# A change to a kernel

A Trainium2 kernel in raw Bass. Each change is traced through the code before it is run; then its result is given, and at the end why.

## The inputs

The reference program's inputs, by name, type and shape:

~~~text
x: float32 [2048, 256]
adj: float32 [2048, 2048]
L0_gnn_weight: float32 [256, 256]
L0_gnn_bias: float32 [256]
L0_gnn_node_w: float32 [256, 1]
L0_gnn_edge_w: float32 [256, 256]
L1_gnn_W_sa: float32 [256, 256]
L1_gnn_a_sa: float32 [1, 512]
L1_gnn_W_gcnb: float32 [256, 256]
L1_gnn_b_gcnb: float32 [256]
L1_gnn_Wa: float32 [1, 512]
L1_gnn_ba: float32 [1]
L1_gnn_Wb: float32 [1, 512]
L1_gnn_bb: float32 [1]
L2_gnn_weight: float32 [256, 256]
L3_gnn_W1: float32 [256, 512]
L3_gnn_b1: float32 [512]
L3_gnn_W2: float32 [512, 512]
L3_gnn_b2: float32 [512]
L3_gnn_W3: float32 [512, 256]
L3_gnn_b3: float32 [256]
~~~

## The kernel

This version passes the check below. Parts that the changes do not touch are left out, as marked.

~~~python
from contextlib import ExitStack
import numpy as np
import concourse.bass as bass
from concourse import mybir
F32 = mybir.dt.float32
F32R = mybir.dt.float32r
BF16 = mybir.dt.bfloat16
F16 = mybir.dt.float16
ALU = mybir.AluOpType
ACT = mybir.ActivationFunctionType
AX_X = mybir.AxisListType.X
RMAX = bass.bass_isa.ReduceOp.max
RADD = bass.bass_isa.ReduceOp.add
HI, LO = 0, 1
class Chain:
    def __init__(self, eng, sem):
        self.eng, self.sem, self.base, self.n = eng, sem, 0, 0
    def link(self, ins):
        ins.then_inc(self.sem, 1)
        self.n += 1
        self.eng.wait_ge(self.sem, self.base + self.n)
# ... lines 22 to 34 left out
def build(nc, x_in, adj_in, w0_in, b0_in, node_in, edge_in, wsa_in, asa_in, wg_in, bg_in,
          wa_in, ba_in, wb_in, bb_in, wl2_in, W1_in, b1_in, W2_in, b2_in, W3_in, b3_in, out):
    N, D = x_in.shape
    HID = W1_in.shape[1]
    P = 128
    T = N // P
    KD = D // P
    KH = HID // P
    CB = 512
    B = N // CB
    TB = CB // P
# ... lines 46 to 50 left out
    XS = 2048.0
    TOP = 16384.0
    RE = 6
    DEEP = RE // 2
    AB = 4
    PAIRS = T // 2
    G_BANK = (6, 7, 4, 5)
    AGG_TILES = (4, 3, 3, 2, 2, 2)
    AHEAD = 3
    P0 = [(what, b, f) for what, b in (("turn", 0), ("turn", 1), ("h", 0), ("turn", 2), ("h", 1), ("turn", 3), ("h", 2),
                                       ("h", 3)) for f in range(KD)]
# ... lines 62 to 68 stand in the diff
    def vec_row(v):
        return v.rearrange("(a n) -> a n", a=1).to_broadcast([P, v.shape[0]])
    ctx = ExitStack()
    with ctx:
        def sb(stack, name, shape, dt=F32):
            return stack.enter_context(nc.sbuf_tensor(name, shape, dt))
        def pair(stack, name, shape, dt=F32R):
            return [sb(stack, name + n, shape, dt) for n in ("_hi", "_lo")]
        def sem(name):
            return ctx.enter_context(nc.semaphore(name))
        before = ExitStack()
        sb(before, "first_block", [P, T, CB], BF16)
# ... lines 81 to 83 left out
        adjT = sb(ctx, "adjT", [P, B, T, CB], BF16)
        x = sb(ctx, "x", [P, T, D])
        before = ExitStack()
        adjb = sb(before, "adjb", [P, AB, N], BF16)
        before.close()
        x16 = sb(ctx, "x16", [P, 2, T, D], F16)
# ... lines 90 to 105 left out
        gw = sb(ctx, "gw", [P, 5])
        ex = sb(ctx, "ex", [P, T, 4])
        vj = sb(ctx, "vj", [P, T, 1])
# ... lines 109 to 111 left out
        def in_room(first, *shape):
            flat = room[:, first:first + int(np.prod(shape))]
# ... lines 114 to 118 left out
        w16 = in_room(KD * (2 * D + 6), KD * (D + 4)).bitcast(F16).rearrange("p (a k n) -> p a k n", a=2, k=KD)
# ... lines 120 to 154 left out
        xT16 = sb(pre1, "xT16", [P, KEPT, GROUP], F16)
        pre1.close()
        agg = pair(lay123, "agg", [P, KD, CB])
        lay1 = ExitStack()
        H = pair(lay1, "H", [P, T, D + 2])
        slrow = sb(lay1, "slrow", [P, N])
# ... lines 161 to 163 left out
        nb = sb(main1, "nb", [P, 2, CB], BF16)
        tm = sb(main1, "tm", [P, RE, CB])
        es = pair(main1, "es", [P, RE, CB])
# ... lines 167 to 173 left out
        hf = sb(lay23, "hf", [P, 2, CB])
        hh = pair(lay23, "hh", [P, KH, CB])
# ... lines 176 to 193 left out
        ps = ctx.enter_context(nc.psum_tensor("ps", [P, 8, CB], F32))
        def bank(n, cols=CB):
            return ps[:, n, 0:cols]
        def bank16(n):
            return ps[:, n, :].bitcast(F16)
        def turned16(t, part, k):
            q = (t % 2 * 2 + part) * KD + k
            return xT16[:, t // 2 % KEPT, q * P:(q + 1) * P]
        def adj(b, jt):
            return adjT[:, bass.ds(b, 1), jt, :].rearrange("p a c -> p (a c)")
        def g16(t, part, c0=0, cols=HID):
            return G[:, t, :].bitcast(F16)[:, part * HID + c0:part * HID + c0 + cols]
        f16 = x16[:, :, :, :].rearrange("p a t d -> p (a t d)").rearrange("p (t c) -> p t c", t=T)
        x_landed = [sem(f"x_landed{c}") for c in range(B)]
        we_landed, we_ready = sem("we_landed"), sem("we_ready")
        w0_landed, adj_landed = sem("w0_landed"), [sem(f"adj_landed{k}") for k in range(AB)]
# ... lines 210 to 219 left out
        adjT_landed = [sem(f"adjT_landed{k}") for k in range(AB)]
        fill_ready, exp_done = sem("fill_ready"), sem("exp_done")
        p_hi, p_lo, sup_hi, sup_lo = sem("p_hi"), sem("p_lo"), sem("sup_hi"), sem("sup_lo")
        PT_landed = [sem(f"PT_landed{part}") for part in (HI, LO)]
        pv_mm, pv_read, xb_ready, xb_used = sem("pv_mm"), sem("pv_read"), sem("xb_ready"), sem("xb_used")
        y_normed = sem("y_normed")
        var_ready, rstd_ready = sem("var_ready"), sem("rstd_ready")
        turns = sem("turns")
        act_own, dve_own, pool_own = sem("act_own"), sem("dve_own"), sem("pool_own")
        l1_done, l2_done = sem("l1_done"), sem("l2_done")
        h1_done, h2_done = sem("h1_done"), sem("h2_done")
        conv_hi, conv_lo = sem("conv_hi"), sem("conv_lo")
# ... lines 232 to 237 stand in the diff
        g_mm, g_ev, gate_tanh, gate_ready = sem("g_mm"), sem("g_ev"), sem("gate_tanh"), sem("gate_ready")
        gated_ready, z_ready, sig_ready = sem("gated_ready"), sem("z_ready"), sem("sig_ready")
        dinv_ready, dsc_ready = sem("dinv_ready"), sem("dsc_ready")
        o2_mm, relu_ready, y2_ready = sem("o2_mm"), sem("relu_ready"), sem("y2_ready")
        h_mm, h_f, h_lo = sem("h_mm"), sem("h_f"), sem("h_lo")
# ... lines 243 to 250 left out
        def _(sp):
# ... lines 252 to 267 left out
            def turn_adj(t):
                sp.wait_ge(adj_landed[t % AB], 16 * (t // AB + 1))
# ... lines 270 to 273 left out
                sp.dma_start_transpose(adjT[:, t // TB, :, t % TB * P:(t % TB + 1) * P], adjb[:, t % AB, :]) \
                    .then_inc(adjT_landed[t % AB], 16)
# ... lines 276 to 279 left out
            for t in range(AB):
                turn_adj(t)
            for t in range(T):
                turn_p(t, HI)
                turn_p(t, LO)
                if t + AB < T:
                    turn_adj(t + AB)
            sp.wait_ge(xb_ready, T)
            sp.dma_start(brow[:, :], vec_row(bg_in)).then_inc(bias1_landed, 16)
            sp.wait_ge(H_ready, 2)
# ... lines 290 to 299 left out
            with sp.Fori(0, T // 2) as i:
                for u in range(2):
                    sp.wait_ge(y_normed, 3 * T + 2 * i + u + 1)
# ... lines 303 to 306 left out
        def _(pool):
# ... lines 308 to 324 left out
            def load_adj(t):
                if t >= AB:
                    pool.wait_ge(adjT_landed[t % AB], 16 * (t // AB))
                    pool.wait_ge(fill_ready, t - AB + 1)
                nc.gpsimd.dma_start(adjb[:, t % AB, :], adj_in[t * P:(t + 1) * P, :]).then_inc(adj_landed[t % AB], 16)
# ... lines 330 to 332 left out
            for t in range(AB + 2):
# ... lines 334 to 337 left out
            nc.gpsimd.partition_all_reduce(g1[:, 1:2], g1[:, 0:1], P, RMAX).then_inc(gmax_ready, 1)
            pool.wait_ge(node_exp, 1)
            nc.gpsimd.partition_all_reduce(nst[:, 4:5], nst[:, 3:4], P, RADD).then_inc(node_sum, 1)
            for t in range(AB + 2, 2 * AB):
                load_adj(t)
# ... lines 343 to 352 stand in the diff
                norm_factor(t, t % 2)
                if t + 2 < T:
                    bias_x(t + 2, t % 2)
                if t + 2 * AB < T:
                    load_adj(t + 2 * AB)
# ... lines 358 to 370 stand in the diff
            nc.gpsimd.tensor_tensor(dinv[:, :], dinv[:, :], mhalf[:, :], ALU.pow).then_inc(dinv_ready, 1)
            with pool.Fori(0, B) as b:
                own.enter(b, TB)
                for k in range(TB):
                    norm_factor(T + b * TB + k, k % 2)
            own.leave(B)
            pool.drain().then_inc(l1_done, 1)
# ... lines 378 to 391 left out
            nc.gpsimd.tensor_tensor(W3s[LO][:, :, :], W3f[:, :, :], W3s[HI][:, :, :].bitcast(F32), ALU.subtract) \
# ... lines 393 to 407 left out
        def _(pe):
            mm = nc.tensor.matmul
            def project(to, s, cols, w, width, tiles=None):
                tiles = tiles or range(KD)
                for k in tiles:
                    for a, b in ((HI, HI), (HI, LO), (LO, HI)):
                        ins = mm(to, s[a][:, k, cols], w[b][:, k, 0:width],
                                 start=(k == 0 and (a, b) == (HI, HI)),
                                 stop=(k == tiles[-1] and a == LO))
                return ins
            pe.wait_ge(const_ready, 3)
            def group0(n):
                if n >= 4:
                    pe.wait_ge(p0_lo, n - 3)
                to = 4 + n % 4
                if n < P0_SUP:
                    what, b, f = P0[n]
                    if what == "turn":
                        pe.wait_ge(x_landed[b], 16)
                        for k in range(TB):
                            ins = nc.tensor.transpose(ps[:, to, k * P:(k + 1) * P],
                                                      x[:, b * TB + k, f * P:(f + 1) * P], ident[:, :])
                    else:
                        pe.wait_ge(we_ready, 1)
                        pe.wait_ge(p0_lo, P0.index(("turn", b, KD - 1)) + 1)
                        for k in range(KD):
                            for p, q in ((HI, HI), (HI, LO), (LO, HI)):
                                ins = mm(bank(to), wes[p][:, k, f * P:(f + 1) * P], xT0[q][:, k, b * CB:(b + 1) * CB],
                                         start=(k == 0 and (p, q) == (HI, HI)), stop=(k == KD - 1 and p == LO))
                else:
                    t = n - P0_SUP
                    pe.wait_ge(w_ready, 1)
                    ins = project(bank(to, D + 2), xT0, slice(t * P, (t + 1) * P), w0s, D + 2)
                ins.then_inc(p0_mm, 1)
            def scores(t):
                if t == 0:
                    pe.wait_ge(p0_lo, P0_SUP)
                for c in range(B):
                    if c % 2 == 0:
                        wait_from(pe, e_read, 2 * (t - 1) + c // 2 + 1)
                    for k in range(KD):
                        for p, q in ((HI, HI), (HI, LO), (LO, HI)):
                            ins = mm(bank(c), hT[p][:, k, t * P:(t + 1) * P], hT[q][:, k, c * CB:(c + 1) * CB],
                                     start=(k == 0 and (p, q) == (HI, HI)), stop=(k == KD - 1 and p == LO))
                    if c % 2:
                        ins.then_inc(e_mm, 1)
            def weighted(t):
                u = t % 2
                wait_from(pe, pv_read, t - 1)
                for part in (HI, LO):
                    pe.wait_ge(PT_landed[part], 16 * (t + 1))
                for jt in range(T):
                    ins = mm(bank(6 + u), PT(HI, u)[:, jt, :], sup[:, jt, :], start=(jt == 0), stop=False,
                             skip_group_check=True)
                    ins = mm(bank(6 + u, D), PT(LO, u)[:, jt, :], sup[:, jt, 0:D], start=False, stop=(jt == T - 1),
                             skip_group_check=True)
                ins.then_inc(pv_mm, 1)
# ... lines 465 to 469 left out
            scores(1)
            pe.wait_ge(p0_lo, P0_GROUPS)
            for t in range(2, T):
                scores(t)
                if t == 2:
# ... lines 475 to 525 stand in the diff
                        wait_from(pe, agg_lo, (layer * B + b) * KD + f - 1)
                    if f == 0 and isinstance(b, int) and b == 0:
                        pe.wait_ge(conv_lo, layer * T + jt + 1)
                    for part in (HI, LO):
                        ins = mm(bank(4 + f), x16[:, part, jt, f * P:(f + 1) * P],
                                 adj(b, jt), start=(jt == 0 and part == HI),
                                 stop=(jt == T - 1 and part == LO))
                    if diag and jt == 0:
                        if isinstance(b, int) and b == 0:
                            pe.wait_ge(conv_lo, layer * T + TB)
                        for k in range(TB):
                            for part in (HI, LO):
                                mm(ps[:, 4 + f, k * P:(k + 1) * P],
                                   tile(x16[:, part, :, f * P:(f + 1) * P], b * TB + k),
                                   identb[:, :], start=False, stop=False, skip_group_check=True)
                    if jt == T - 1:
# ... lines 542 to 547 stand in the diff
                    for k in range(TB):
                        if jt == 0 and b:
                            pe.wait_ge(z_ready, (b - 1) * TB + k + 1)
                        for p, q in ((HI, HI), (HI, LO), (LO, HI)):
                            ins = mm(bank(k, D + 2), es[p][:, (b * T + jt) % RE, k * P:(k + 1) * P], H[q][:, jt, :],
                                     start=(jt == 0 and (p, q) == (HI, HI)), stop=(jt == T - 1 and p == LO))
                ins.then_inc(e_used, 1)
            def neighbours(b):
                pe.wait_ge(agg_lo, (b + 1) * KD)
# ... lines 557 to 582 stand in the diff
            def out2(b):
                pe.wait_ge(w_ready, 3)
                for k in range(TB):
                    if k == 0:
                        pe.wait_ge(agg_lo, (B + b + 1) * KD)
                    pe.wait_ge(relu_ready, TB + (b - 1) * TB + k + 1)
                    project(bank(k, D), agg, slice(k * P, (k + 1) * P), wls, D).then_inc(o2_mm, 1)
            for jt in range(T):
                for f in range(KD):
                    aggregate_tiles(1, 0, f, (jt,), diag=True)
# ... lines 593 to 598 left out
            def hidden1(b):
                pe.wait_ge(agg_lo, (2 * B + b + 1) * KD)
                for o in range(KH):
                    pe.wait_ge(h_f, 2 + b * KH + o - 1)
                    for k in range(KD):
                        for p, q in ((HI, HI), (HI, LO), (LO, HI)):
                            ins = mm(bank(o % 2), W1s[p][:, k, o * P:(o + 1) * P], agg[q][:, k, :],
                                     start=(k == 0 and (p, q) == (HI, HI)), stop=(k == KD - 1 and p == LO))
                    ins.then_inc(h_mm, 1)
            def rows(b, ws, width):
                for k in range(TB):
                    n = b * TB + k
                    pe.wait_ge(r_copied, 2 + n - 1)
                    for o in range(KH):
                        if k == 0:
                            pe.wait_ge(h_lo, 2 + b * KH + o + 1)
                        for p, q in ((HI, HI), (HI, LO), (LO, HI)):
                            ins = mm(bank(2 + k % 2, width), hh[p][:, o, k * P:(k + 1) * P], ws[q][:, o, :],
                                     start=(o == 0 and (p, q) == (HI, HI)), stop=(o == KH - 1 and p == LO))
                    ins.then_inc(r_mm, 1)
            for jt in range(T):
                for f in range(KD):
                    aggregate_tiles(2, 0, f, (jt,))
# ... lines 622 to 630 left out
            def hidden2(b, o):
                pe.wait_ge(h_f, 2 + (B + b - 1) * KH + o + 1)
                for jt in range(T):
                    for part in (HI, LO):
                        ins = mm(bank(4 + o), g16(jt, part, o * P, P), adj(b, jt),
                                 start=(jt == 0 and part == HI), stop=(jt == T - 1 and part == LO))
                ins.then_inc(h_mm, 1)
            for jt in range(T):
                pe.wait_ge(c3_lo, jt + 1)
                for o in range(KH):
                    for part in (HI, LO):
                        ins = mm(bank(4 + o), g16(jt, part, o * P, P), adj(0, jt),
                                 start=(jt == 0 and part == HI), stop=(jt == T - 1 and part == LO))
                    if jt == T - 1:
                        ins.then_inc(h_mm, 1)
# ... lines 646 to 653 left out
            def out3(b, k):
                t, u = TB * b + k, k % 2
                wait_from(pe, o3_read, t - 1)
                for jt in range(T):
                    if isinstance(t, int) and t == 0:
                        pe.wait_ge(c3_lo, T + jt + 1)
                    ins = mm(bank(u), adjT[:, bass.ds(b, 1), jt, k * P:(k + 1) * P].rearrange("p a c -> p (a c)"), f16[:, jt, :], start=(jt == 0),
                             stop=(jt == T - 1))
                ins.then_inc(o3_mm, 1)
# ... lines 663 to 668 left out
        def _(act):
# ... lines 670 to 672 left out
            run = nc.scalar.activation
            def group0(n):
                act.wait_ge(p0_mm, n + 1)
                if n < P0_SUP:
                    what, b, f = P0[n]
                    to = (xT0 if what == "turn" else hT)[HI][:, f, b * CB:(b + 1) * CB]
                    run(to, bank(4 + n % 4), ACT.Copy).then_inc(p0_hi, 1)
                else:
                    run(supf[:, n - P0_SUP, :], bank(4 + n % 4, D), ACT.Copy).then_inc(p0_hi, 1)
            def make_fill(t):
                act.wait_ge(adj_landed[t % AB], 16 * (t // AB + 1))
                if t >= 2:
                    act.wait_ge(e_read, 2 * (t - 1))
                run(fill[:, t % 2, :], adjb[:, t % AB, :], ACT.Copy, scale=BIG, bias=-BIG,
                    accum_out=deg[:, t:t + 1]).then_inc(fill_ready, 1)
            def exp_row(t):
                act.wait_ge(e_maxed, t + 1)
                run(em[:, t % 2, :], em[:, t % 2, :], ACT.Exp, bias=negm[:, t:t + 1], accum_out=Z[:, t:t + 1]) \
                    .then_inc(exp_done, 1)
            def p_high(t):
                wait_from(act, PT_landed[HI], 16 * t)
                act.wait_ge(exp_done, t + 1)
                for h in range(2):
                    cols = slice(h * HALF, (h + 1) * HALF)
                    run(ph[:, cols], em[:, t % 2, cols], ACT.Copy, scale=TOP).then_inc(p_hi, 1)
# ... lines 698 to 706 left out
            make_fill(1)
            for n in range(P0_SUP + 6, P0_GROUPS):
                group0(n)
            act.wait_ge(node_neg, 1)
            run(nl[:, :], nl[:, :], ACT.Exp, bias=nst[:, 2:3], accum_out=nst[:, 3:4]).then_inc(node_exp, 1)
            act.wait_ge(scale_ready, 1)
# ... lines 713 to 718 stand in the diff
            make_fill(3)
            for t in range(2, T):
                exp_row(t)
# ... lines 722 to 750 stand in the diff
            def edge_exp(b, pair):
                n, s = b * PAIRS + pair, slice(2 * (b * PAIRS + pair) % RE, 2 * (b * PAIRS + pair) % RE + 2)
                act.wait_ge(tm_ready, 2 * (n + 1))
                wait_from(act, e_used, n + 1 - DEEP)
                own.link(run(es[HI][:, s, :], tm[:, s, :], ACT.Exp, scale=SLOPE - 1.0))
                run(tm[:, s, :], tm[:, s, :], ACT.Exp, scale=SLOPE - 1.0).then_inc(ef_ready, 1)
            def gates(b):
                act.wait_ge(g_ev, (b + 1) * TB)
                run(gate[:, :, :], gate[:, :, :], ACT.Tanh, scale=0.5).then_inc(gate_tanh, 1)
            def gated(b):
                act.wait_ge(gate_ready, b + 1)
                for k in range(TB):
                    run(g4[:, k, :], g4[:, k, :], ACT.Copy, scale=gate[:, k, 1:2]).then_inc(gated_ready, 1)
            def sigmoid(b, k):
                m = b * TB + k
                act.wait_ge(z_ready, m + 1)
                own.link(run(z[:, k, :], z[:, k, :], ACT.Tanh, scale=0.5))
                act.wait_ge(y_normed, T + m - 1)
                run(y[:, k % 2, :], z[:, k, :], ACT.Copy, scale=0.5, bias=0.5).then_inc(sig_ready, 1)
            def block1(b):
                for pair in range(DEEP, PAIRS):
                    if b and pair - DEEP < TB:
                        sigmoid(b - 1, pair - DEEP)
                    edge_exp(b, pair)
                    if pair == 6:
                        for f in range(KD):
                            agg_high(0, b, f)
                gates(b)
                if b < B - 1:
                    edge_exp(b + 1, 0)
                gated(b)
# ... lines 782 to 791 stand in the diff
            for b in range(B):
                block1(b)
            def conv_high(layer, t, scale):
                if t >= T - TB:
                    act.wait_ge(y_normed, layer * T + t + 1)
                run(x16[:, HI, t, :], x[:, t, :], ACT.Copy, scale=scale).then_inc(conv_hi, 1)
            act.wait_ge(agg_mm, B * KD)
            act.wait_ge(dsc_ready, 1)
            for t in range(T):
                if t >= 4 and t % 2 == 0 and t // 2 - 2 < TB:
                    sigmoid(B - 1, t // 2 - 2)
                conv_high(1, t, dsc[:, t:t + 1])
            act.drain().then_inc(l1_done, 1)
            def relu2(b, tiles=range(TB)):
                for k in tiles:
# ... lines 807 to 809 left out
                    run(xb[:, k % 2, :], bank(k, D), ACT.Relu, scale=dinv[:, bass.ds(n, 1)]).then_inc(relu_ready, 1)
# ... lines 811 to 817 left out
            for k in range(TB):
                relu2(B - 1, (k,))
                for t in range(3 * k, 3 * k + 3):
                    conv_high(2, t, XS)
            for t in range(T - TB, T):
                conv_high(2, t, XS)
            act.wait_ge(wh_landed, 80)
            for f, s in ((W1f[:, :, :], W1s), (W2f, W2s)):
                run(s[HI][:, :, :], f, ACT.Copy).then_inc(wp_hi, 1)
# ... lines 827 to 829 left out
            def hidden(b, o, frm, bias, scale):
                n = b * KH + o
                act.wait_ge(h_mm, n + 1)
                run(hh[HI][:, o, :], bank(frm), ACT.Relu, bias=bias[:, o:o + 1], scale=scale)
                act.wait_ge(h_lo, 2 + n - 1)
                run(hf[:, o % 2, :], bank(frm), ACT.Relu, bias=bias[:, o:o + 1], scale=scale).then_inc(h_f, 1)
            def rows(b, to, first, width):
                for k in range(TB):
                    act.wait_ge(r_mm, b * TB + k + 1)
                    run(tile(to, b * TB + k + first), bank(2 + k % 2, width), ACT.Copy).then_inc(r_copied, 1)
# ... lines 840 to 852 left out
            for t in range(T):
                wait_from(act, c3_lo, t - AHEAD + 1)
                run(g16(t, HI), G[:, t + AHEAD, :], ACT.Copy, scale=g1[:, 2:3]).then_inc(c3_hi, 1)
# ... lines 856 to 865 left out
            for t in range(T):
                run(f16[:, t, 0:D], F[:, t, :], ACT.Copy, scale=g1[:, 2:3]).then_inc(c3_hi, 1)
        @block.vector
        def _(dve):
# ... lines 870 to 872 left out
            tt, stt, ts = nc.vector.tensor_tensor, nc.vector.scalar_tensor_tensor, nc.vector.tensor_scalar
            def split(full, parts):
                own.link(nc.vector.tensor_copy(parts[HI][:, :, :], full))
                own.link(tt(parts[LO][:, :, :], full, parts[HI][:, :, :].bitcast(F32), ALU.subtract))
            def low(to, frm, high):
                return tt(to, frm, high.bitcast(F32), ALU.subtract)
            def normed(m, u, to):
                dve.wait_ge(rstd_ready, m + 1)
                ts(to, y[:, u, :], mv[:, u, 0:1], rstd[:, u, 1:2], ALU.subtract, ALU.mult).then_inc(y_normed, 1)
            def y_free(m):
                dve.wait_ge(y_normed, m - 1)
# ... lines 884 to 889 left out
            low(wes[LO][:, :, :], we[:, :, :], wes[HI][:, :, :]).then_inc(we_ready, 1)
            for n, (what, b, f) in enumerate(P0):
                if n == P0_SUP - 2:
# ... lines 893 to 895 left out
                    low(w0s[LO][:, :, :], w0x[:, :, :], w0s[HI][:, :, :]).then_inc(w_ready, 1)
                dve.wait_ge(p0_hi, n + 1)
                parts, cols = (xT0 if what == "turn" else hT), slice(b * CB, (b + 1) * CB)
                low(parts[LO][:, f, cols], bank(4 + n % 4), parts[HI][:, f, cols]).then_inc(p0_lo, 1)
            def scale_of(n):
                dve.wait_ge(gmax_ready, n)
                own.link(ts(g1[:, 3:4], g1[:, 1:2], 1e-30, 1.0 / TOP, ALU.max, ALU.mult))
                nc.vector.reciprocal(g1[:, 2:3], g1[:, 3:4]).then_inc(scale_ready, 1)
            def masked_max(t, u, h):
                dve.wait_ge(e_mm, 2 * t + h + 1)
                pause(dve, turns)
                banks = ps[:, 2 * h:2 * h + 2, :].rearrange("p a b -> p (a b)")
                cols = slice(h * HALF, (h + 1) * HALF)
                nc.vector.tensor_tensor_reduce(out=em[:, u, cols], in0=banks, in1=fill[:, t % 2, cols], scale=1.0,
                                               scalar=-3.0e38, op0=ALU.add, op1=ALU.max,
                                               accum_out=mx[:, u, h:h + 1]).then_inc(e_read, 1)
            def p_low(t, u):
                wait_from(dve, PT_landed[LO], 16 * t)
                for h in range(2):
                    dve.wait_ge(p_hi, 2 * t + h + 1)
                    cols = slice(h * HALF, (h + 1) * HALF)
                    stt(pl[:, cols], em[:, u, cols], TOP, ph[:, cols], ALU.mult, ALU.subtract).then_inc(p_lo, 1)
            def final0(t, u):
                dve.wait_ge(exp_done, t + 1)
                own.link(ts(rowf[:, u, 0:1], negm[:, t:t + 1], BIG / 2, nl[:, t:t + 1], ALU.is_lt, ALU.mult))
                own.link(nc.vector.reciprocal(rowf[:, u, 1:2], Z[:, t:t + 1]))
                own.link(tt(rowf[:, u, 2:3], rowf[:, u, 0:1], rowf[:, u, 1:2], ALU.mult))
                dve.wait_ge(pv_mm, t + 1)
                dve.wait_ge(xb_ready, t + 1)
                stt(y[:, u, :], bank(6 + u, D), rowf[:, u, 2:3], xb[:, u, :], ALU.mult, ALU.add).then_inc(xb_used, 1)
                dve.wait_ge(xb_used, t + 1)
                stt(y[:, u, :], ps[:, 6 + u, D:2 * D], rowf[:, u, 2:3], y[:, u, :], ALU.mult, ALU.add) \
# ... lines 928 to 936 stand in the diff
            def weight_products():
                dve.wait_ge(wt1_landed, 7 * 16)
                for k in range(KD):
                    for g, c in ((0, D), (1, 0)):
                        own.link(nc.vector.tensor_tensor_reduce(
                            out=scr, in0=wsx[:, k, 0:D], in1=arow[:, c:c + D], scale=1.0, scalar=0.0,
                            op0=ALU.mult, op1=ALU.add, accum_out=wsx[:, k, D + g:D + g + 1]))
                nc.vector.tensor_reduce(gw[:, 0:1], wsx.rearrange("p a b -> p (a b)"), AX_X, ALU.max,
                                        apply_absolute_value=True).then_inc(wsmax_ready, 1)
            def weight_parts():
                dve.wait_ge(wsmax_all, 1)
                own.link(ts(gw[:, 3:4], gw[:, 1:2], 1e-30, 1.0 / TOP, ALU.max, ALU.mult))
                own.link(nc.vector.reciprocal(gw[:, 2:3], gw[:, 3:4]))
                own.link(ts(gw[:, 3:4], gw[:, 3:4], 1.0 / XS, None, ALU.mult))
                own.link(ts(gw[:, 4:5], gw[:, 3:4], -SLOPE, None, ALU.mult))
                own.link(ts(w16[:, HI, :, :], wsx, gw[:, 2:3], None, ALU.mult))
                stt(w16[:, LO, :, :], wsx, gw[:, 2:3], w16[:, HI, :, :], ALU.mult, ALU.subtract) \
# ... lines 954 to 974 stand in the diff
            maxima(0, 0)
            for t in range(T):
                n = P0_SUP + t
                dve.wait_ge(p0_hi, n + 1)
                own.link(nc.vector.tensor_copy(nl[:, t:t + 1], ps[:, 4 + n % 4, D:D + 1]))
                nc.vector.tensor_reduce(smax[:, t:t + 1], bank(4 + n % 4, D), AX_X, ALU.max,
# ... lines 981 to 986 left out
            ts(nst[:, 2:3], nst[:, 1:2], -1.0, None, ALU.mult).then_inc(node_neg, 1)
            scale_of(1)
            maxima(1, 1)
            for c in range(TB):
                part0 = slice(c * T // TB, (c + 1) * T // TB)
                dve.wait_ge(sup_hi, c + 1)
                stt(sup[:, part0, D:2 * D], supf[:, part0, :], g1[:, 2:3], sup[:, part0, 0:D], ALU.mult, ALU.subtract) \
# ... lines 994 to 997 left out
            own.link(ts(nst[:, 3:4], nst[:, 3:4], g1[:, 3:4], 1.0 / TOP, ALU.mult, ALU.mult))
            own.link(ts(nl[:, :], nl[:, :], nst[:, 3:4], None, ALU.mult))
            for t in range(2, T):
                round0(t)
                if t == 4:
# ... lines 1003 to 1030 stand in the diff
                dve.wait_ge(bias1_landed, 48)
                own.link(tt(ex[:, :, 2:4], ex[:, :, 2:4], bab[:, :, :].to_broadcast([P, T, 2]), ALU.add))
                dve.sem_inc(ex_ready, 1)
                dve.wait_ge(dinv_ready, 1)
                ts(dsc[:, :], dinv[:, :], XS, None, ALU.mult).then_inc(dsc_ready, 1)
                dve.wait_ge(w_exp, 1)
                own.link(ts(wi[:, :], wi[:, :], EPS, None, ALU.mult))
            def agg_low(layer, b, f):
                dve.wait_ge(agg_hi, (layer * B + b) * KD + f + 1)
                stt(agg[LO][:, f, :], bank(4 + f), 1.0 / XS, agg[HI][:, f, :].bitcast(F32),
                    ALU.mult, ALU.subtract).then_inc(agg_lo, 1)
            def edge_scores(b, pair):
                j0 = 2 * pair
                own.link(ts(nb[:, :, :], adjT[:, bass.ds(b, 1), j0:j0 + 2, :].rearrange("p a j c -> p (a j) c"), -1.0, -FAR, ALU.add, ALU.mult))
                wait_from(dve, es_lo, b * PAIRS + pair + 1 - DEEP)
                for jt in (j0, j0 + 1):
                    stt(tm[:, (b * T + jt) % RE, :], slrow[:, b * CB:(b + 1) * CB], ex[:, jt, 0:1], nb[:, jt % 2, :],
                        ALU.add, ALU.max).then_inc(tm_ready, 1)
                dve.wait_ge(tm_ready, 2 * (b * PAIRS + pair + 1))
            def edge_low(b, pair):
                n, s = b * PAIRS + pair, slice(2 * (b * PAIRS + pair) % RE, 2 * (b * PAIRS + pair) % RE + 2)
                dve.wait_ge(ef_ready, n + 1)
                wait_from(dve, e_used, n + 1 - DEEP)
                low(es[LO][:, s, :], tm[:, s, :], es[HI][:, s, :]).then_inc(es_lo, 1)
            def neighbours(b):
                for k in range(TB):
# ... lines 1057 to 1059 left out
                    own.link(tt(g4[:, k, :], bank(G_BANK[k], D), brow[:, :], ALU.add))
                    tt(gate[:, k, :], ps[:, G_BANK[k], D:D + 2], tile(ex, n)[:, 2:4], ALU.add).then_inc(g_ev, 1)
            def make_gates(b):
                dve.wait_ge(gate_tanh, b + 1)
                ts(gate[:, :, :], gate[:, :, :], 0.5, 0.5, ALU.mult, ALU.add).then_inc(gate_ready, 1)
            def joined(b):
                dve.wait_ge(e_used, (b + 1) * PAIRS)
                own.link(tt(rz[:, :], ps[:, 0:TB, D:D + 1].rearrange("p a b -> p (a b)"),
# ... lines 1068 to 1070 left out
                own.link(stt(rz[:, :], rz[:, :], gw[:, 3:4], gate[:, :, 0], ALU.mult, ALU.mult))
                for k in range(TB):
                    n = b * TB + k
                    dve.wait_ge(gated_ready, n + 1)
                    stt(z[:, k, :], bank(k, D), rz[:, k:k + 1], g4[:, k, :], ALU.mult, ALU.add) \
# ... lines 1076 to 1086 left out
            def block1(b):
                last = b == B - 1
# ... lines 1089 to 1098 left out
                if not last:
                    edge_scores(b + 1, 0)
                make_gates(b)
                if last:
# ... lines 1103 to 1107 left out
                if not last:
                    edge_scores(b + 1, 1)
                    edge_low(b + 1, 1)
                    edge_scores(b + 1, 2)
            def conv_low(layer, t, scale):
                dve.wait_ge(conv_hi, layer * T + t + 1)
                stt(x16[:, LO, t, :], x[:, t, :], scale, x16[:, HI, t, :], ALU.mult, ALU.subtract) \
# ... lines 1115 to 1123 stand in the diff
            gate_parts()
            dve.wait_ge(sl_read, B)
            for b in range(B):
                block1(b)
            for k in range(TB):
                conv_low(1, 4 + 2 * k, dsc[:, 4 + 2 * k:5 + 2 * k])
# ... lines 1130 to 1137 left out
            low(wls[LO][:, :, :], wlf[:, :, :], wls[HI][:, :, :]).then_inc(w_ready, 1)
            def block2(b, between=lambda k: None):
                for k in range(TB):
# ... lines 1141 to 1148 left out
                    between(k)
# ... lines 1150 to 1159 left out
            block2(B - 1, lambda k: [conv_low(2, t, XS) for t in range(3 * k, 3 * k + 3)])
            for t in range(T - TB, T):
                conv_low(2, t, XS)
            for n, (f, s) in enumerate(((W1f[:, :, :], W1s), (W2f, W2s))):
                dve.wait_ge(wp_hi, n + 1)
                low(s[LO][:, :, :], f, s[HI][:, :, :]).then_inc(wp_ready, 1)
            dve.drain().then_inc(l2_done, 1)
            dve.wait_ge(l2_done, 4)
            def hidden_low(b):
                for o in range(KH):
                    dve.wait_ge(h_f, 2 + b * KH + o + 1)
                    low(hh[LO][:, o, :], hf[:, o % 2, :], hh[HI][:, o, :]).then_inc(h_lo, 1)
            def rows_max(b, of, ahead, first=0):
                for k in range(TB):
                    n = b * TB + k
                    dve.wait_ge(r_copied, 2 + n + 1)
                    nc.vector.tensor_reduce(gm[:, bass.ds(n - first, 1)], tile(of, n - first + ahead), AX_X,
# ... lines 1177 to 1192 left out
            for t in range(T):
                dve.wait_ge(c3_hi, t + 1)
                stt(g16(t, LO), G[:, t + AHEAD, :], g1[:, 2:3], g16(t, HI), ALU.mult, ALU.subtract) \
# ... lines 1196 to 1204 left out
            for t in range(T):
                dve.wait_ge(c3_hi, T + t + 1)
                stt(f16[:, t, D:2 * D], F[:, t, :], g1[:, 2:3], f16[:, t, 0:D], ALU.mult, ALU.subtract) \
                    .then_inc(c3_lo, 1)
            def final3(t, u):
# ... lines 1210 to 1212 left out
                stt(y[:, u, :], bank(u, D), g1[:, 3:4], xb[:, u, :], ALU.mult, ALU.add).then_inc(xb_used, 1)
                dve.wait_ge(xb_used, T + t + 1)
                stt(y[:, u, :], ps[:, u, D:2 * D], g1[:, 3:4], y[:, u, :], ALU.mult, ALU.add).then_inc(o3_read, 1)
# ... lines 1216 to 1250 left out
~~~

## The check

Each version is built for the chip and then run in the instruction-level simulator with its race detector on. The run must end, and the outputs must be finite and agree with the reference within bounds. A version can fail by a data race, a semaphore race, a deadlock, NaN or inf, wrong values, a read of memory that it has not written, or a refusal by the build. The simulator fills memory that was never written with NaN and refuses most reads of bytes that still belong to an earlier tile.

## Change 1, to the kernel above

~~~diff
--- before.py
+++ after.py
@@ -62,7 +62,10 @@
     P0_SUP = len(P0)
     P0_GROUPS = P0_SUP + T
     TURNS, GROUP, KEPT = T // 2, 4 * KD * P, 3
-    AGG_FIRST = (8, 2, 2, 2, 1, 1)
+    CONV_ROUND = {T - 2: (range(0, 3), range(3, 5)), T - 1: (range(5, 8), range(8, 10))}
+    TURN_BANK = (4, 5, 6, 6, 6, 7, 6, 6)
+    AGG_EARLY = 8
+    AGG_FIRST = (2, 2, 1, 1, 1, 1)
     assert HID == CB and N == 2 * 8 * P
     def w_tiles(w):
         return w.rearrange("(k p) n -> p k n", p=P)
@@ -232,6 +235,7 @@
         agg_mm, agg_hi, agg_lo = sem("agg_mm"), sem("agg_hi"), sem("agg_lo")
         wsmax_ready, wsmax_all, w16_ready = sem("wsmax_ready"), sem("wsmax_all"), sem("w16_ready")
         t16_mm, t16_read, sl_mm, sl_read = sem("t16_mm"), sem("t16_read"), sem("sl_mm"), sem("sl_read")
+        ex_made = sem("ex_made")
         p1_mm, p1_hi, p1_lo, ex_ready = sem("p1_mm"), sem("p1_hi"), sem("p1_lo"), sem("ex_ready")
         w_exp, H_ready = sem("w_exp"), sem("H_ready")
         tm_ready, ef_ready, es_lo, e_used = sem("tm_ready"), sem("ef_ready"), sem("es_lo"), sem("e_used")
@@ -343,10 +347,6 @@
             bias_x(0, 0)
             bias_x(1, 1)
             def conv_high(t):
-                if t == 0:
-                    pool.wait_ge(fill_ready, T)
-                    for k in range(AB):
-                        pool.wait_ge(adjT_landed[k], 16 * (T // AB))
                 pool.wait_ge(y_normed, t + 1)
                 nc.gpsimd.tensor_scalar(x16[:, HI, t, :], x[:, t, :], XS, None, ALU.mult).then_inc(conv_hi, 1)
             for t in range(T):
@@ -358,13 +358,7 @@
                 if t == 2:
                     pool.wait_ge(wsmax_ready, 1)
                     nc.gpsimd.partition_all_reduce(gw[:, 1:2], gw[:, 0:1], P, RMAX).then_inc(wsmax_all, 1)
-                if t == T - 5:
-                    for c in range(7):
-                        conv_high(c)
-                if t == T - 4:
-                    for c in range(7, 12):
-                        conv_high(c)
-                if t >= T - 3:
+                if t >= T - 2:
                     conv_high(t - 1)
             conv_high(T - 1)
             own.link(nc.gpsimd.tensor_scalar(dinv[:, :], deg[:, :], 1.0 / BIG, N + 1.0, ALU.mult, ALU.add))
@@ -475,51 +469,48 @@
                     pe.wait_ge(sup_lo, TB)
                 weighted(t - 2)
             def turn16(g):
+                to = TURN_BANK[g]
                 pe.wait_ge(conv_lo, 2 * g + 2)
-                if g >= 2:
-                    pe.wait_ge(t16_read, g - 1)
+                if g == 2:
+                    pe.wait_ge(pv_read, T - 1)
+                if g == 5:
+                    pe.wait_ge(pv_read, T)
+                if to in TURN_BANK[:g]:
+                    pe.wait_ge(t16_read, max(n for n in range(g) if TURN_BANK[n] == to) + 1)
                 for i in range(2):
                     for part in (HI, LO):
                         for k in range(KD):
                             q = (2 * i + part) * KD + k
-                            ins = nc.tensor.transpose(bank16(4 + g % 2)[:, q * P:(q + 1) * P],
+                            ins = nc.tensor.transpose(bank16(to)[:, q * P:(q + 1) * P],
                                                       x16[:, part, 2 * g + i, k * P:(k + 1) * P], identb[:, :])
                 ins.then_inc(t16_mm, 1)
-            def project16(t):
-                if t == 0:
+            def project16(g):
+                if g == 0:
                     pe.wait_ge(w16_ready, 1)
                     pe.wait_ge(e_read, 2 * T)
-                if t >= 4:
-                    pe.wait_ge(p1_hi, t - 3)
-                    pe.wait_ge(p1_lo, t - 3)
-                pe.wait_ge(t16_read, t // 2 + 1)
-                for k in range(KD):
-                    for p, q in ((HI, HI), (HI, LO), (LO, HI)):
-                        ins = mm(bank(t % 4, D + 4), turned16(t, p, k), w16[:, q, k, :],
-                                 start=(k == 0 and (p, q) == (HI, HI)), stop=(k == KD - 1 and p == LO))
+                if g >= 2:
+                    pe.wait_ge(p1_hi, 2 * g - 2)
+                    pe.wait_ge(p1_lo, 2 * g - 2)
+                    pe.wait_ge(ex_made, g - 1)
+                pe.wait_ge(t16_read, g + 1)
+                for t in (2 * g, 2 * g + 1):
+                    for k in range(KD):
+                        for p, q in ((HI, HI), (HI, LO), (LO, HI)):
+                            ins = mm(bank(t % 4, D + 4), turned16(t, p, k), w16[:, q, k, :],
+                                     start=(k == 0 and (p, q) == (HI, HI)), stop=(k == KD - 1 and p == LO))
                 ins.then_inc(p1_mm, 1)
             def left_row(b):
+                pe.wait_ge(ex_made, 2 * b + 2)
                 if b == 0:
-                    pe.wait_ge(p1_lo, T)
-                    pe.wait_ge(pv_read, T)
-                if b >= 2:
-                    pe.wait_ge(sl_read, b - 1)
+                    pe.wait_ge(t16_read, 6)
+                if b == 2:
+                    pe.wait_ge(t16_read, TURNS)
+                if b % 2:
+                    pe.wait_ge(sl_read, (b + 1) // 2)
                 for k in range(TB):
-                    ins = nc.tensor.transpose(ps[:, 6 + b % 2, k * P:(k + 1) * P],
+                    ins = nc.tensor.transpose(ps[:, 6 if b == 2 else 7, k * P:(k + 1) * P],
                                               ex[:, b * TB + k, 1:2].to_broadcast([P, P]), ident[:, :])
                 ins.then_inc(sl_mm, 1)
-            weighted(T - 2)
-            turn16(0)
-            for g in range(1, TURNS):
-                if g == 3:
-                    weighted(T - 1)
-                turn16(g)
-                project16(2 * g - 2)
-                project16(2 * g - 1)
-            project16(T - 2)
-            project16(T - 1)
-            left_row(0)
-            left_row(1)
             def aggregate_tiles(layer, b, f, jts, diag=False):
                 for jt in jts:
                     if jt == 0:
@@ -542,6 +533,28 @@
                         ins.then_inc(agg_mm, 1)
             def aggregate(layer, b, f, diag=False):
                 aggregate_tiles(layer, b, f, range(T), diag)
+            def agg_early(*jts):
+                for jt in jts:
+                    if jt == 0:
+                        pe.wait_ge(t16_read, 2)
+                        for k in range(AB):
+                            pe.wait_ge(adjT_landed[k], 16 * (T // AB))
+                    for f in range(KD):
+                        aggregate_tiles(0, 0, f, (jt,))
+            weighted(T - 2)
+            turn16(0)
+            turn16(1)
+            project16(0)
+            weighted(T - 1)
+            for g in range(1, TURNS - 1):
+                turn16(g + 1)
+                project16(g)
+                agg_early(g - 1)
+                if g == 4:
+                    left_row(0)
+            project16(TURNS - 1)
+            agg_early(TURNS - 2, TURNS - 1)
+            left_row(1)
             def attend(b, pair):
                 pe.wait_ge(es_lo, b * PAIRS + pair + 1)
                 for jt in (2 * pair, 2 * pair + 1):
@@ -557,26 +570,24 @@
                 for k in range(TB):
                     project(bank(G_BANK[k], D + 2), agg, slice(k * P, (k + 1) * P), wgs, D + 2).then_inc(g_mm, 1)
             def block1(b):
-                first, tiles = 0, AGG_TILES if b else AGG_FIRST
+                first, tiles = (0, AGG_TILES) if b else (AGG_EARLY, AGG_FIRST)
                 wait_from(pe, g_ev, b * TB)
                 for pair in range(PAIRS):
                     if pair < len(tiles):
                         for jt in range(first, first + tiles[pair]):
                             for f in range(KD):
                                 aggregate_tiles(0, b, f, (jt,))
-                            if b == 0 and jt == 3:
-                                left_row(2)
-                                left_row(3)
                         first += tiles[pair]
                     if b == 0 and pair == 0:
+                        left_row(2)
+                        left_row(3)
                         pe.wait_ge(H_ready, 2)
+                        pe.wait_ge(p1_lo, T)
                     attend(b, pair)
                     if pair == len(tiles) - 1:
                         if b == 0:
                             pe.wait_ge(sl_read, B)
                         neighbours(b)
-            for k in range(AB):
-                pe.wait_ge(adjT_landed[k], 16 * (T // AB))
             for b in range(B):
                 block1(b)
             pe.drain().then_inc(l1_done, 1)
@@ -713,6 +724,14 @@
             for c in range(TB):
                 part0 = slice(c * T // TB, (c + 1) * T // TB)
                 run(sup[:, part0, 0:D], supf[:, part0, :], ACT.Copy, scale=g1[:, 2:3]).then_inc(sup_hi, 1)
+            def conv_high(tiles):
+                for t in tiles:
+                    if t == 0:
+                        act.wait_ge(fill_ready, T)
+                        for k in (0, 1):
+                            act.wait_ge(adjT_landed[k], 16 * (T // AB))
+                    act.wait_ge(y_normed, t + 1)
+                    run(x16[:, HI, t, :], x[:, t, :], ACT.Copy, scale=XS).then_inc(conv_hi, 1)
             make_fill(2)
             exp_row(1)
             p_high(1)
@@ -722,29 +741,29 @@
                 p_high(t)
                 if t + 2 < T:
                     make_fill(t + 2)
+                if t == T - 3:
+                    conv_high(range(7))
+                if t == T - 2:
+                    conv_high(range(7, 11))
+            conv_high(range(11, 13))
             def turned_read(g):
                 act.wait_ge(t16_mm, g + 1)
                 act.wait_ge(e_read, 2 * T)
                 if g >= KEPT:
-                    act.wait_ge(p1_mm, 2 * (g - KEPT) + 2)
-                run(xT16[:, g % KEPT, :], bank16(4 + g % 2), ACT.Copy).then_inc(t16_read, 1)
-            def projected(t):
-                act.wait_ge(p1_mm, t + 1)
-                own.link(run(vj[:, t, :], ps[:, t % 4, D:D + 1], ACT.Exp, scale=gw[:, 4:5]))
-                run(H[HI][:, t, 0:D], bank(t % 4, D), ACT.Copy, scale=vj[:, t, :]).then_inc(p1_hi, 1)
+                    act.wait_ge(p1_mm, g - KEPT + 1)
+                run(xT16[:, g % KEPT, :], bank16(TURN_BANK[g]), ACT.Copy).then_inc(t16_read, 1)
+            def projected(g):
+                act.wait_ge(p1_mm, g + 1)
+                two, at = slice(2 * g, 2 * g + 2), 2 * (g % 2)
+                own.link(run(vj[:, two, :], ps[:, at:at + 2, D:D + 1], ACT.Exp, scale=gw[:, 4:5]))
+                for i in range(2):
+                    t = 2 * g + i
+                    run(H[HI][:, t, 0:D], bank(at + i, D), ACT.Copy, scale=vj[:, t, :]).then_inc(p1_hi, 1)
+            def column(first, last):
+                run(H[HI][:, first:last, D:D + 1], vj[:, first:last, :], ACT.Copy).then_inc(H_ready, 1)
             def left_row(b):
                 act.wait_ge(sl_mm, b + 1)
-                run(slrow[:, b * CB:(b + 1) * CB], bank(6 + b % 2), ACT.Copy).then_inc(sl_read, 1)
-            turned_read(0)
-            for g in range(1, TURNS):
-                turned_read(g)
-                projected(2 * g - 2)
-                projected(2 * g - 1)
-            projected(T - 2)
-            projected(T - 1)
-            run(H[HI][:, :, D:D + 1], vj[:, :, :], ACT.Copy).then_inc(H_ready, 1)
-            left_row(0)
-            left_row(1)
+                run(slrow[:, b * CB:(b + 1) * CB], bank(6 if b == 2 else 7), ACT.Copy).then_inc(sl_read, 1)
             def agg_high(layer, b, f):
                 act.wait_ge(agg_mm, (layer * B + b) * KD + f + 1)
                 run(agg[HI][:, f, :], bank(4 + f), ACT.Copy, scale=1.0 / XS).then_inc(agg_hi, 1)
@@ -782,10 +801,21 @@
                 if b < B - 1:
                     edge_exp(b + 1, 1)
                     edge_exp(b + 1, 2)
+            turned_read(0)
+            turned_read(1)
+            projected(0)
+            for g in range(1, TURNS - 1):
+                turned_read(g + 1)
+                projected(g)
+                if g == 4:
+                    left_row(0)
             edge_exp(0, 0)
+            projected(TURNS - 1)
+            column(0, T)
+            left_row(1)
+            edge_exp(0, 1)
             left_row(2)
             left_row(3)
-            edge_exp(0, 1)
             act.wait_ge(ex_ready, 1)
             run(wi[:, :], ex[:, :, 1], ACT.Exp, scale=SLOPE).then_inc(w_exp, 1)
             edge_exp(0, 2)
@@ -928,9 +958,10 @@
                     .then_inc(pv_read, 1)
                 dve.wait_ge(pv_read, t + 1)
                 moments(u)
-            def maxima(t, u):
+            def maxima(t, u, between=()):
                 dve.wait_ge(fill_ready, t + 1)
                 masked_max(t, u, 0)
+                conv_first(between)
                 masked_max(t, u, 1)
                 dve.wait_ge(e_read, 2 * t + 2)
                 ts(negm[:, t:t + 1], mx[:, u, 0:1], mx[:, u, 1:2], -1.0, ALU.max, ALU.mult).then_inc(e_maxed, 1)
@@ -954,21 +985,28 @@
                     .then_inc(w16_ready, 1)
             def conv_first(tiles):
                 for t in tiles:
+                    if t == 0:
+                        dve.wait_ge(fill_ready, T)
+                        for k in (2, 3):
+                            dve.wait_ge(adjT_landed[k], 16 * (T // AB))
                     dve.wait_ge(conv_hi, t + 1)
                     stt(x16[:, LO, t, :], x[:, t, :], XS, x16[:, HI, t, :], ALU.mult, ALU.subtract) \
                         .then_inc(conv_lo, 1)
-            def projected(t):
-                dve.wait_ge(p1_hi, t + 1)
-                own.link(ts(ex[:, t, :], ps[:, t % 4, D:D + 4], gw[:, 3:4], None, ALU.mult))
-                stt(H[LO][:, t, 0:D], bank(t % 4, D), vj[:, t, :], H[HI][:, t, 0:D].bitcast(F32),
-                    ALU.mult, ALU.subtract).then_inc(p1_lo, 1)
+            def projected(g):
+                two, at = slice(2 * g, 2 * g + 2), 2 * (g % 2)
+                dve.wait_ge(p1_mm, g + 1)
+                ts(ex[:, two, :], ps[:, at:at + 2, D:D + 4], gw[:, 3:4], None, ALU.mult).then_inc(ex_made, 1)
+                for i in range(2):
+                    t = 2 * g + i
+                    dve.wait_ge(p1_hi, t + 1)
+                    stt(H[LO][:, t, 0:D], bank(at + i, D), vj[:, t, :], H[HI][:, t, 0:D].bitcast(F32),
+                        ALU.mult, ALU.subtract).then_inc(p1_lo, 1)
             def round0(t):
                 u = t % 2
-                maxima(t, u)
+                maxima(t, u, CONV_ROUND.get(t, ((), ()))[0])
                 if t >= 3:
                     final0(t - 3, 1 - u)
-                if t == T - 1:
-                    conv_first(range(3))
+                conv_first(CONV_ROUND.get(t, ((), ()))[1])
                 p_low(t, u)
                 if t >= 3:
                     normed(t - 3, 1 - u, x[:, t - 3, :])
@@ -1003,28 +1041,24 @@
                     weight_products()
                 if t == 6:
                     weight_parts()
-            conv_first(range(3, 10))
+            conv_first(range(10, 12))
             final0(T - 3, 1)
-            conv_first(range(10, 12))
+            conv_first(range(12, 13))
             normed(T - 3, 1, x[:, T - 3, :])
-            conv_first(range(12, 13))
             for part in (HI, LO):
                 own.link(nc.vector.memset(H[part][:, :, D + 1:D + 2].bitcast(F32), 0.0))
             final0(T - 2, 0)
             conv_first(range(13, 14))
+            projected(0)
             normed(T - 2, 0, x[:, T - 2, :])
-            for t in range(4):
-                projected(t)
+            conv_first(range(T - 2, T - 1))
             final0(T - 1, 1)
-            conv_first(range(T - 2, T - 1))
+            projected(1)
             normed(T - 1, 1, x[:, T - 1, :])
-            for t in range(4, 6):
-                projected(t)
+            projected(2)
             conv_first(range(T - 1, T))
-            for t in range(6, T):
-                projected(t)
-            dve.wait_ge(H_ready, 1)
-            low(H[LO][:, :, D:D + 1], vj[:, :, :], H[HI][:, :, D:D + 1]).then_inc(H_ready, 1)
+            for g in range(3, 6):
+                projected(g)
             def gate_parts():
                 split(wgx, wgs)
                 dve.sem_inc(w_ready, 1)
@@ -1115,9 +1149,15 @@
                     .then_inc(conv_lo, 1)
             for k in range(AB):
                 dve.wait_ge(adjT_landed[k], 16 * (T // AB))
+            dve.wait_ge(ex_made, 6)
             dve.wait_ge(sl_read, 1)
             edge_scores(0, 0)
+            projected(TURNS - 2)
             edge_scores(0, 1)
+            projected(TURNS - 1)
+            dve.wait_ge(H_ready, 1)
+            low(H[LO][:, :, D:D + 1], vj[:, :, :], H[HI][:, :, D:D + 1]).then_inc(H_ready, 1)
+            dve.wait_ge(ex_made, TURNS)
             edge_low(0, 0)
             edge_low(0, 1)
             edge_scores(0, 2)
~~~

### Trace

1. Hunks in order.
- Constants: `CONV_ROUND`, `TURN_BANK`, `AGG_EARLY`, `AGG_FIRST`; new semaphore `ex_made`.
- Pool: `conv_high` loses its `fill_ready`/`adjT_landed` waits; tiles 0..12 leave Pool, 13..15 stay.
- PE: `turn16` banks (4,5,6,6,6,7,6,6); `project16` works by pairs in banks 0..3; `left_row` uses banks 7,7,6,7; `agg_early` accumulates in banks 4 and 5; `block1` resumes at jt 8.
- ACT: new `conv_high` for tiles 0..12 (x16 HI); `projected` by pairs; `column`; reordered tail.
- DVE: `conv_first` between the maxima and in the tail; `projected` by pairs, incrementing `ex_made`; tail reordered; `edge_scores(0, 0)` starts earlier.
Sizes: N=2048, T=16, CB=512, B=4, TB=4, AB=4, PAIRS=TURNS=8. From `ps[:, 6 + u, D:2 * D]` and the bank uses, D=256, KD=2.

2. Aggregation counts. `agg_early` covers jt 0..7, then 2+2+1+1+1+1 = 8 more. The total is 16, with `jt == T - 1` reached at pair 5, where `neighbours` follows. This closes.

3. x16 over adjb. Do the removed Pool waits leave x16 exposed? adjb is 4 slots of 4096 B. x16 HI is 16·256·2 = 8192 B, slots 0 and 1; LO is slots 2 and 3. ACT waits `fill_ready` 16 and `adjT_landed` 0,1 before HI. DVE waits `fill_ready` 16 and `adjT_landed` 2,3 before LO. Pool's first write, tile 13, waits `y_normed` 14. That comes from `normed(13)`, issued after DVE observed `conv_hi`, hence after ACT's waits. Ordered through that chain.

4. `conv_hi` now has two incrementers within layer 0. Can Pool's increment satisfy a wait meant for ACT? Pool's first needs `y_normed` 14. On DVE, `conv_first(range(12, 13))` waits `conv_hi` 13 before `normed(T - 3, ...)` makes `y_normed` 14. All thirteen ACT increments are therefore in before Pool's first, and no mixing remains.

5. PE banks. `turn16(2)` into bank 6 waits `pv_read` 15, the read of `weighted(14)`. `turn16(5)` into bank 7 waits `pv_read` 16. `turn16(3)` waits `t16_read` 3, `turn16(4)` waits 4, `turn16(6)` waits 5, `turn16(7)` waits 7. `agg_early(0)` waits `t16_read` 2 before using banks 4 and 5. `left_row(0)` into bank 7 waits `t16_read` 6; `left_row(1)` waits `sl_read` 1; `left_row(2)` into bank 6 waits `t16_read` 8; `left_row(3)` waits `sl_read` 2. `project16(2)` into banks 0,1 waits `p1_hi` 2, `p1_lo` 2, `ex_made` 1. Each reuse is covered.

6. `projected(g)` on ACT and DVE. ACT waits `p1_mm` g+1, then Exp reads `ps[:, at:at + 2, D:D + 1]`. DVE also waits only `p1_mm` g+1, then reads `ps[:, at:at + 2, D:D + 4]`. Formerly DVE waited `p1_hi`, after ACT. Now two engines may read the same two banks and all quadrants with nothing ordering them. The Trainium skill's PSUM page counts ScalarE read against VectorE read in one bank and quadrant as a collision. Whether the simulator's detector counts two reads is not settled by the printed lines. This is a real suspicion, left open.

7. DVE tail against Pool, run by hand. Pool's loop body is `norm_factor(t, t % 2)`, bias, load, then `if t >= T - 2: conv_high(t - 1)`. So Pool's end is: norm_factor(14), conv_high(13), norm_factor(15), conv_high(14), then conv_high(15) after the loop.

8. DVE's end: final0(13), conv_first(12), normed(13), memsets, final0(14), conv_first(13), projected(0), normed(14), conv_first(14), final0(15), projected(1), normed(15).
- conv_first(13) waits `conv_hi` 14: 13 from ACT plus Pool's conv_high(13). That needs norm_factor(14), fed by the moments in final0(14), already issued. It passes.
- projected(0) waits `p1_mm` 1: PE has weighted(14), turn16(0), turn16(1), project16(0), needing `conv_lo` 4 and ACT's `turned_read(0)`, which follows tile 12 at `y_normed` 13. It passes.
- normed(14) waits `rstd_ready` 15, from norm_factor(14). It passes.
- conv_first(14), `conv_first(range(T - 2, T - 1))`, waits `conv_hi` 15. The fifteenth increment can only be Pool's conv_high(14).

9. Can Pool reach conv_high(14)? It is issued after norm_factor(15). The body of `norm_factor` is left out. Its result is the `rstd_ready` count that `normed(m)` waits on as m+1, and its input must be the variance of tile 15. That is produced by `moments(u)` at the end of `final0(T - 1, 1)`. DVE issues that final0 only after the blocked conv_first(14). Pool waits for DVE's final0(15); DVE waits for Pool's conv_high(14).

10. Does anything else break the ring? ACT's `conv_high` ends with `range(11, 13)`; its layer-1 increments come much later, past `agg_mm` 8, which itself needs `conv_lo` 16. The old order was `final0(T - 1, 1)` followed by `conv_first(range(T - 2, T - 1))`, so the statistics were issued first. The diff swaps these two while Pool's order for tile 14 is unchanged. The ring stands on every schedule, provided norm_factor(15) waits for its own tile's moments, as its data demand.

11. Remaining places. `edge_scores(0, 0)` waits `ex_made` 6 and `sl_read` 1, covering ex tiles 0 and 1 and the first slrow block. `H_ready` 1 comes from ACT `column(0, T)`, and attend waits `H_ready` 2 and `p1_lo` 16. These lie past the stall.

12. Forecast. The certain fault is the DVE–Pool ring at tile 14: `conv_hi` stays at 14 while DVE needs 15, and PE and ACT then starve behind it. The unordered paired bank reads of step 6 occur slightly earlier, but count only if read against read is flagged. A deadlock is the more likely outcome.

Verdict before the run: it deadlocks (chance of passing: 5 in 100).

### Result

The version failed with a data race.

~~~text
PsumBankConflict: PSUM bank conflict (core 0): DVE READ(ps) and the earlier Activation READ(ps) both use PSUM bank 0, partitions 0-31, and nothing orders them: the earlier instruction is Activation instruction #118 and engine DVE is only synchronized with Activation instructions through #115.
Prior Instruction I-5434 : ACT Activation wait:S[act_own]>=1 out=[dt.float32r@H_hi_set:[[4128, 128], [1, 256]]] in=[dt.float32@ps_set:[[4096, 128], [1, 256]], 0, dt.float32@vj_set:[[16, 128], [1, 1]], 0] func=ActivationFunctionType.Copy  update:S[p1_hi]++1
Current Instruction I-6888 : DVE TensorScalarPtr wait:S[p1_mm]>=1 out=[dt.float32@ex_set:[[64, 128], [1, 8]]] in=[dt.float32@ps_set+256:[[4096, 128], [512, 2], [1, 4]], dt.float32@gw_set+3:[[5, 128], [1, 1]]] op0=AluOpType.mult reverse0=False op1=AluOpType.bypass reverse1=False apply_transpose=False is_tensor_scalar_addr=False is_scalar_tensor_tensor=False is_tensor_tensor_scan=False negate_second_output=False  update:S[ex_made]++1
~~~

## Trying a fix

Step 6 found this: I-6888 waits only `p1_mm`, so its bank 0 read is unordered with I-5434, Activation #118; DVE is synchronized through #115. The paired read needs `p1_hi` 2g + 2, covering both copies. Step 9's ring is also mended: `final0(T - 1, 1)` goes first.

~~~diff
--- before.py
+++ after.py
@@ -995,5 +995,5 @@
             def projected(g):
                 two, at = slice(2 * g, 2 * g + 2), 2 * (g % 2)
-                dve.wait_ge(p1_mm, g + 1)
+                dve.wait_ge(p1_hi, 2 * g + 2)
                 ts(ex[:, two, :], ps[:, at:at + 2, D:D + 4], gw[:, 3:4], None, ALU.mult).then_inc(ex_made, 1)
                 for i in range(2):
@@ -1052,6 +1052,6 @@
             projected(0)
             normed(T - 2, 0, x[:, T - 2, :])
+            final0(T - 1, 1)
             conv_first(range(T - 2, T - 1))
-            final0(T - 1, 1)
             projected(1)
             normed(T - 1, 1, x[:, T - 1, :])
~~~

ACT reads both banks before its second `p1_hi` increment of the pair, and `project16` still waits for `p1_hi`, `p1_lo` and `ex_made` before reuse. ACT needs nothing from DVE's `projected(g)` to finish that pair, so the stronger wait closes no ring. With the statistics of tile 15 issued first, Pool can reach `conv_high(14)`. The remaining risk is left-out memory overlap between the earlier edge tiles and buffers still in use. Chance of passing: 80 in 100.

The patched version passed the check.

The run confirms that the patched version passes the check; it was not run on a chip. The wait on `p1_hi` cures the race and gives up the overlap of DVE's `ex` read with ACT's Copies. The swap gives up the place of `conv_first(range(T - 2, T - 1))` ahead of `final0(T - 1, 1)`. No run tested the swap alone, and the ring rests on the left-out body of `norm_factor`, so its need is not proven. The later `dve.wait_ge(p1_hi, t + 1)` is now redundant.

## Why change 1 failed

Two engines may not access one PSUM bank and quadrant unordered, and two reads count. Before the change, `dve.wait_ge(p1_hi, t + 1)` stood ahead of the `ex` read and protected it.

A chip is harmed too if the reads overlap. The Trainium skill's PSUM page gives ScalarE-read against VectorE-read on one bank and quadrant as a `PSUM_COLLISION`, disjoint columns included, with mostly wrong data.

The trace in hindsight. Step 6 stood on the fault and did not decide it. It cited the rule that ScalarE and VectorE reads of one bank and quadrant collide, then left the matter "not settled by the printed lines". Step 8 next wrote that `projected(0)` passes, having checked only that its waits could be met. The cited rule made the missing order a fault on the chip; only the detector's treatment of two reads was open. PE raises `p1_mm` before ACT's reads of that pair, which themselves wait for it, so that semaphore cannot order DVE behind those reads.

Step 12 noted that the reads come before the ring, yet called the ring the certain fault, although it rests on the left-out `norm_factor`, and forecast a deadlock. The run stopped at the race. The race does not need the ring to be absent: `projected(0)` is issued before `conv_first(range(T - 2, T - 1))`.

The ring looks sound as a second, later fault, but no run showed it. The patched version does not have it, since DVE issues `final0(T - 1, 1)` before it waits for tile 14.

To carry over. When a change drops or replaces a wait, check whether two engines now touch one PSUM bank and quadrant unordered; two reads, even of different columns, count. A third engine's semaphore that both of them wait for, as `p1_mm` is here, does not order the two against each other.
